# A change to a kernel

A Trainium2 kernel in raw Bass. Each change is traced through the code before it is run; then its result is given, and at the end why.

## The inputs

The reference program's inputs, by name, type and shape:

~~~text
x: float32 [2, 2048, 512]
cond_8: float32 [2, 8]
L0_cond_weight: float32 [8, 512, 512]
L0_cond_mask: float32 [512, 512]
L0_cond_bias: float32 [512]
L0_ffn_w_gate: float32 [2048, 512]
L0_ffn_w_up: float32 [2048, 512]
L0_ffn_w_down: float32 [512, 2048]
~~~

## The kernel

This version passes the check below. Parts that the changes do not touch are left out, as marked.

~~~python
from contextlib import ExitStack
import concourse.bass as bass
from concourse import mybir
F32 = mybir.dt.float32
BF16 = mybir.dt.bfloat16
F16 = mybir.dt.float16
ALU = mybir.AluOpType
ACT = mybir.ActivationFunctionType
AX = mybir.AxisListType
P = 128
BATCH, SEQ, HID, INNER, G = 2, 2048, 512, 2048, 8
TILES = BATCH * SEQ // P
HALF = TILES // BATCH
KH = HID // P
CH = INNER // 512
# ... lines 16 to 21 left out
XSLOTS = 8
LATE = TILES - 2
# ... lines 24 to 31 left out
ROUND = 12582912.0
QMAX = 127.0
FLOOR = 1e-5
GATE, UP, MIX = 4, 0, 6
GA, GB, LAST = (4, 6, 0), (5, 7, 3), (6, 7, UP)
DOWN, UDOWN = 2, 3
GFIRST = 3
GROUPS = HALF - GFIRST
GSTEP = 2 * GFIRST
USTEP = 10
# ... lines 42 to 45 left out
NB = HID // 2
# ... lines 47 to 58 left out
KB = KI // 2
QBUF = 4
LOOP = range(3, 7)
def build(nc, xT, x, y_col, wcond, mask, bias, w_gate, w_up, w_down, out):
    with ExitStack() as ctx:
        def sb(name, shape, dt):
            return ctx.enter_context(nc.sbuf_tensor(name, shape, dt))
        def sem(name):
            return ctx.enter_context(nc.semaphore(name))
        tern_gate = sb("tern_gate", [P, CH, KH, 512], F16)
        tern_up = sb("tern_up", [P, CH, KH, 512], F16)
# ... lines 70 to 81 left out
        prod = area[:, 0:4096].rearrange("p (b n) -> p b n", b=2)
        qsum = area[:, 4096:6144].bitcast(F16).rearrange("p (i k n) -> p i k n", i=4, k=KB)
        q2 = area[:, 6144:7168].bitcast(F16)
# ... lines 85 to 95 left out
        ushared = post[:, 3584:4096]
# ... lines 97 to 101 left out
        bias_sb = sb("bias_sb", [P, HID], F32)
# ... lines 103 to 122 left out
        p_scale = sb("p_scale", [P, 2], F32)
# ... lines 124 to 130 left out
        ps = ctx.enter_context(nc.psum_tensor("ps", [P, 8, 512], F32))
        s_small = sem("s_small")
        s_bias = sem("s_bias")
        s_mask = [[sem(f"s_mask{b}_{k}") for k in range(KH)] for b in range(BATCH)]
        s_wc = [[sem(f"s_wc{k}_{i}") for i in range(4)] for k in range(KH)]
# ... lines 136 to 138 left out
        s_q2T = [sem(f"s_q2T{i}") for i in range(2)]
# ... lines 140 to 180 left out
        prod_ready = sem("prod_ready")
        part_ready = sem("part_ready")
        p_col = sem("p_col")
# ... lines 184 to 186 left out
        even_rounded = sem("even_rounded")
# ... lines 188 to 190 left out
        up_half_psum = sem("up_half_psum")
# ... lines 192 to 197 left out
        gc22_done = [sem(f"gc22_done{q}") for q in range(3)]
        gsilu_ready = [sem(f"gsilu_ready{q}") for q in range(2)]
# ... lines 200 to 210 left out
        q2_ready = [sem(f"q2_ready{i}") for i in range(2)]
        down_psum = sem("down_psum")
        result_ready = sem("result_ready")
# ... lines 214 to 220 stand in the diff
                   tern_down[:, :].rearrange("p (a k) n -> p a (k n)", a=PIECES).bitcast(BF16)]
        terns = [tern_gate[:, :].rearrange("p c k n -> p c (k n)"), tern_up[:, :].rearrange("p c k n -> p c (k n)"),
                 tern_down[:, :].rearrange("p (a k) n -> p a (k n)", a=PIECES)]
# ... lines 224 to 227 left out
        def _(sp):
# ... lines 229 to 254 left out
            sp.dma_start(bias_sb[:, :], bias.partition_broadcast(P)).then_inc(s_bias, 16)
# ... lines 256 to 269 left out
            sp.wait_ge(mix_psum, 2 * KH)
# ... lines 271 to 300 left out
            def transpose_q2(t):
                if t >= QBUF:
                    sp.wait_ge(down_psum, 7 * ((t - QBUF) // 2 + 1))
                for half in range(2):
                    sp.wait_ge(q2_ready[half], t + 1)
                    sp.dma_start_transpose(q2T[:, t % QBUF, KB * half:KB * half + KB, :],
                                           q2[:, 1024 * half:1024 * half + 1024]).then_inc(s_q2T[half], 16)
            def store(t):
                par = t % 2
                sp.wait_ge(result_ready, t + 1)
                sp.dma_start(out[t], result[:, par]).then_inc(s_store[par], 16)
                if t + 2 < LATE:
                    sp.dma_start(x_res[:, par], x[t + 2]).then_inc(s_xres[par], 16)
# ... lines 314 to 323 stand in the diff
                if s == 4:
                    for q in range(QSLOTS):
                        sp.wait_ge(s_qT[q], 16 * (TILES // QSLOTS))
                    for i in range(2):
                        sp.dma_start(x_tail[:, i], x[LATE + i]).then_inc(s_xtail, 16)
            transpose_q2(TILES - 1)
            store(LATE - 2)
            sp.wait_ge(last_ready, 1)
            sp.dma_start(out[LATE], h_sb[:, 0]).then_inc(s_last, 16)
            for half in range(2):
                cut = slice(NB * half, NB * half + NB)
                sp.wait_ge(last_ready, 2 + half)
                sp.dma_start(out[LATE + 1][:, cut], h_sb[:, 1, cut]).then_inc(s_last, 16)
# ... lines 337 to 340 left out
        def _(pool):
# ... lines 342 to 346 left out
            def combine_gate(q):
                combos, done = gcombo[q], gcombo_ready[q]
                pool.wait_ge(tern_done, PIECES)
                pool.wait_ge(cond_psum, LATE - 2 if q == 0 else LATE)
# ... lines 351 to 359 left out
            def combine_cond(b):
# ... lines 361 to 363 left out
                pool.wait_ge((w_bot0_ready, w_bot1_ready)[b], KH)
# ... lines 365 to 370 left out
            def apply_mask(k):
                pool.wait_ge(half_merged, 2 * k + 2)
                pool.wait_ge(s_mask[1][k], 16)
                nc.gpsimd.tensor_tensor(w_bot[:, 1, k], w_bot[:, 1, k], mask_sb[:, 1, k], ALU.mult).then_inc(w_bot1_ready, 1)
# ... lines 375 to 425 left out
            def unit_of(t):
                pool.wait_ge(p_col, 3 * t + 1)
                nc.gpsimd.tensor_scalar(out_unit[:, t:t + 1], p_max[:, t % 2:t % 2 + 1], up_step[:, t:t + 1], w_mean[:, 2:3],
                                        ALU.mult, ALU.mult).then_inc(unit_done, 1)
            def finish_first(j):
# ... lines 431 to 433 left out
                nc.gpsimd.tensor_tensor(result[:, 0], result[:, 0], x_res[:, 0], ALU.add).then_inc(result_ready, 1)
            def scale_c22(j):
                pool.wait_ge(c22_done, j + 1)
                nc.gpsimd.tensor_scalar(result[:, 1, NB:HID], result[:, 1, NB:HID], out_unit[:, 2 * j + 1:2 * j + 2], 1.0,
                                        ALU.mult, ALU.mult).then_inc(c22_scaled, 1)
            def finish_second(j):
# ... lines 440 to 442 left out
                nc.gpsimd.tensor_tensor(result[:, 1], result[:, 1], x_res[:, 1], ALU.add).then_inc(result_ready, 1)
            def add_tiles(g, i):
                t0, t1, b = GSTEP + 2 * g, GSTEP + 2 * g + 1, g % 2
                a11, a12, a21, a22 = qT[:, t0, 0:2], qT[:, t0, 2:4], qT[:, t1, 0:2], qT[:, t1, 2:4]
                if i == 0:
                    if g == 0:
                        pool.wait_ge(cond_psum, TILES)
                        for q in range(QSLOTS):
                            pool.wait_ge(s_qT[q], 16 * ((LATE - 1 - q) // QSLOTS + 1))
                    if g == GROUPS - 1:
                        for q in range(QSLOTS):
                            pool.wait_ge(s_qT[q], 16 * (TILES // QSLOTS))
# ... lines 455 to 461 left out
                in0, in1, op = ((a21, a22, ALU.add), (gsum[:, b, 0], a11, ALU.subtract), (a11, a21, ALU.subtract),
                                (a12, gsum[:, b, 1], ALU.subtract))[i]
                nc.gpsimd.tensor_tensor(gsum[:, b, i], in0, in1, op).then_inc(gsum_ready, 1)
            def combine_up(k):
                b11, b12, b21, b22 = tern_up[:, 0, k], tern_up[:, 2, k], tern_up[:, 0, 2 + k], tern_up[:, 2, 2 + k]
                if k == 0:
                    pool.wait_ge(prod_ready, 4 * GSTEP)
# ... lines 469 to 478 left out
                pool.wait_ge(down_psum, 7 * j - 2)
                nc.gpsimd.tensor_tensor(qsum[:, 3], q2T[:, b0, KB:KI], qsum[:, 1], ALU.subtract).then_inc(sum3_ready, 1)
            def second_sum(j):
# ... lines 482 to 505 stand in the diff
            for t in range(USTEP - 1):
                if t % 2 == 0:
                    if GSTEP - 2 <= t:
# ... lines 509 to 521 left out
                    combine_up(t - GSTEP)
                unit_of(t)
                if t == 1:
                    combine_gate(1)
# ... lines 526 to 534 stand in the diff
                finish_second((t - 5) // 2)
                unit_of(t)
                second_sum((t - 3) // 2)
                if t + 1 < TILES - 2:
                    add_tiles((t - GSTEP + 3) // 2, 0)
                    add_tiles((t - GSTEP + 3) // 2, 1)
# ... lines 541 to 548 stand in the diff
            finish_first(PAIRS - 1)
            scale_c22(PAIRS - 1)
            finish_second(PAIRS - 1)
        @block.scalar
        def _(act):
            def abs_sum_piece(m, a):
                act.wait_ge(s_raw[m][a], 16)
                if m == 2 and a == 0:
                    act.wait_ge(w_bot1_ready, KH)
# ... lines 558 to 560 left out
            def cond_convert(t):
# ... lines 562 to 564 left out
                nc.scalar.activation(q_sb[:, q], h_sb[:, slot], ACT.Copy, bias=-ROUND).then_inc(q_ready, 1)
            def cond_round(t):
                slot = t % HSLOTS
                act.wait_ge(h_col, 3 * t + 3)
                nc.scalar.activation(h_sb[:, slot], h_sb[:, slot], ACT.Copy, bias=ROUND, scale=h_inv[:, slot:slot + 1]
# ... lines 570 to 572 left out
            def seed_bias(r):
# ... lines 574 to 578 left out
                nc.scalar.activation(ps[:, pair_banks(r)[1], 0:NB], bias_sb[:, 0:NB], ACT.Copy).then_inc(cond_seeded, 1)
            def copy_first(r):
# ... lines 581 to 584 left out
                nc.scalar.activation(ps[:, b0, 0:NB], ps[:, b1, 0:NB], ACT.Copy).then_inc(cond_copied, 1)
            def scale_down(a):
                act.wait_ge(mean_step, 9)
                nc.scalar.activation(raws[2][:, a], raws[2][:, a], ACT.Copy, bias=ROUND, scale=w_inv[:, 2:3]).then_inc(scaled_down, 1)
            def pair_round(r, i):
# ... lines 590 to 592 left out
                nc.scalar.activation(h_sb[:, t % HSLOTS], ps[:, pair_banks(r)[i]], ACT.Copy, bias=ROUND, scale=h_inv[:, c:c + 1]
# ... lines 594 to 600 left out
            def silu_chunk(s, i):
# ... lines 602 to 605 left out
                if n >= 2:
                    act.wait_ge(prod_ready, n - 1)
                bank = (GATE, GATE + 1)[i % 2] if s < GSTEP - 1 else GB[i % 2]
                nc.scalar.activation(silu[:, n % 2], ps[:, bank], ACT.Silu, scale=unit_column(s)).then_inc(silu_ready, 1)
            def copy_gshared(g, q):
                act.wait_ge(group_psum[q], 7 * g + 1)
                if g > 0:
                    act.wait_ge(gc22_done[q], g)
                nc.scalar.activation(gshared[:, q], ps[:, GA[q]], ACT.Copy).then_inc(gshared_copied[q], 1)
            def copy_ushared(n):
                act.wait_ge(group_psum[2], 7 * n + 1)
                if n > 0:
                    act.wait_ge(gc22_done[2], n)
# ... lines 619 to 625 stand in the diff
                if g == 0:
                    act.wait_ge(silu_ready, 4 * GSTEP)
                nc.scalar.activation(ps[:, GB[q]], ps[:, GA[q]], ACT.Copy).then_inc(gseed_copied[q], 1)
            def silu_block(g, q, i):
# ... lines 630 to 634 left out
                else:
                    act.wait_ge(gc22_done[q], g + 1)
                if g > 0 or i >= 2:
                    act.wait_ge(prod_ready, 4 * s + q + (-3, -1, 1, 3)[i])
                source = (ps[:, GB[q]], ps[:, GB[q]], ps[:, GA[q]], gc22[:, q])[i]
                nc.scalar.activation(gsilu[:, q, i % 2], source, ACT.Silu, scale=unit_column(s + i // 2)
                                     ).then_inc(gsilu_ready[q], 1)
            def round_tile(t, par):
# ... lines 643 to 652 stand in the diff
                else:
                    act.wait_ge(last_rounded, half + 1)
                if t > 0:
                    act.wait_ge(s_q2T[half], 16 * t)
                nc.scalar.activation(q2[:, 1024 * half:1024 * half + 1024], prod[:, par, 1024 * half:1024 * half + 1024],
                                     ACT.Copy, bias=-ROUND).then_inc(q2_ready[half], 1)
            def copy_shared(j):
# ... lines 660 to 662 left out
                bank, cut = down_places(j)[1]
                nc.scalar.activation(shared, ps[:, bank, cut], ACT.Copy).then_inc(shared_copied, 1)
            def copy_seed(j):
                act.wait_ge(down_psum, 7 * j + 2)
                act.wait_ge(shared_copied, j + 1)
                (abank, acut), (bank, cut) = down_places(j)
                nc.scalar.activation(ps[:, bank, cut], ps[:, abank, acut], ACT.Copy).then_inc(seed_copied, 1)
            def scale_c11(j):
# ... lines 671 to 674 left out
                bank, cut = down_places(j)[1]
                nc.scalar.activation(result[:, 0, 0:NB], ps[:, bank, cut], ACT.Copy, scale=out_unit[:, 2 * j:2 * j + 1]
                                     ).then_inc(c11_out, 1)
            def scale_c12(j):
# ... lines 679 to 682 left out
                bank, cut = down_places(j)[1]
                nc.scalar.activation(result[:, 0, NB:HID], ps[:, bank, cut], ACT.Copy, scale=out_unit[:, 2 * j:2 * j + 1]
# ... lines 685 to 731 left out
            def even_step(s):
# ... lines 733 to 744 left out
                if g is not None:
                    convert(s - 2, 0, 1)
# ... lines 747 to 754 left out
                if s > 0:
                    convert(s - 1, 1, 0)
                if j is not None:
                    scale_c12(j)
                if s > 0:
                    convert(s - 1, 1, 1)
                if g is None:
                    silu_chunk(s, 3)
                if s == 2:
                    cond_round(LATE + 1)
# ... lines 765 to 776 left out
                copy_useed(nxt - UFIRST)
                copy_seed(j)
            def last_step():
                for i in (2, 3):
# ... lines 781 to 787 stand in the diff
                j, g = (s - 4) // 2, (s - GSTEP) // 2
                for q in range(2):
                    silu_block(g, q, 0)
                round_tile(s - 1, 1)
                scale_c11(j)
                for q in range(2):
                    silu_block(g, q, 1)
                convert(s - 1, 1, 0)
                convert(s - 1, 1, 1)
                scale_c12(j)
            for i in range(4):
                nc.scalar.dma_start(wc[:, 0, 2 * i:2 * i + 2], wcond[0, :, 2 * i:2 * i + 2]).then_inc(s_wc[0][i], 16)
            act.wait_ge(s_small, 16)
            nc.scalar.activation(warm[:, :], y_sb[:, 0:1], ACT.Silu)
            act.wait_ge(half_ready, 1)
            for k in range(KH):
                act.wait_ge(mix_psum, 2 * k + 1)
                for b in range(BATCH):
                    nc.scalar.activation(w_bot[:, b, k], ps[:, MIX], ACT.Copy, scale=half_on[:, b:b + 1]
# ... lines 807 to 858 left out
            act.wait_ge(result_ready, LATE)
            nc.scalar.dma_start(out[LATE - 1], result[:, 1]).then_inc(s_store[1], 16)
        @block.vector
        def _(dve):
            def mix_weights():
# ... lines 864 to 866 left out
                nc.vector.tensor_reduce(half_on[:, :], ident[:, :].rearrange("p (c h m) -> p h c m", h=2, m=T16), AX.XY,
                                        ALU.add).then_inc(half_ready, 1)
# ... lines 869 to 874 left out
            def merge_halves(k):
                for b in range(BATCH):
                    dve.wait_ge(mix_psum, 2 * k + 2)
                    dve.wait_ge(half_copied, 2 * k + b + 1)
                    nc.vector.scalar_tensor_tensor(out=w_bot[:, b, k], in0=ps[:, MIX + 1], scalar=half_on[:, 1 - b:2 - b],
                                                   in1=w_bot[:, b, k], op0=ALU.mult, op1=ALU.add).then_inc(half_merged, 1)
                    if b == 0:
                        apply_mask(k)
            def apply_mask(k):
                dve.wait_ge(half_merged, 2 * k + 1)
                dve.wait_ge(s_mask[0][k], 16)
                nc.vector.tensor_tensor(w_bot[:, 0, k], w_bot[:, 0, k], mask_sb[:, 0, k], ALU.mult).then_inc(w_bot0_ready, 1)
            def weight_mean(m):
                dve.wait_ge(abs_all_done, m + 1)
                nc.vector.tensor_reduce(w_mean[:, 3:4], ps[:, SUM_BANK[m], 0:PIECES], AX.X, ALU.add).then_inc(mean_step, 1)
# ... lines 890 to 894 left out
            def ternary_piece(m, a):
# ... lines 896 to 900 left out
                nc.vector.tensor_scalar(terns[m][:, a], raws[m][:, a], -ROUND, 1.0, ALU.add, ALU.min).then_inc(clipped, 1)
                dve.wait_ge(clipped, n + 1)
                nc.vector.tensor_scalar(terns[m][:, a], terns[m][:, a], -1.0, None, ALU.max).then_inc(tern_done, 1)
            def cond_tile(t):
# ... lines 905 to 908 left out
                nc.vector.tensor_tensor(h_sb[:, slot], ps[:, cond_bank(t)], bias_sb[:, :], ALU.add).then_inc(h_ready, 1)
# ... lines 910 to 921 left out
            def pair_share(r):
                dve.wait_ge(bias_diff_ready, 1)
                if r == PAIR0:
                    dve.wait_ge(w_bot1_ready, KH)
# ... lines 926 to 928 left out
            def pair_seed(r):
# ... lines 930 to 932 left out
                nc.vector.tensor_tensor(ps[:, b0, NB:HID], ps[:, b1, 0:NB], pair_shared(r), ALU.add).then_inc(cond_summed, 1)
            def pair_c22(r):
# ... lines 935 to 937 left out
                nc.vector.tensor_tensor(ps[:, b1, NB:HID], ps[:, b1, 0:NB], pair_shared(r), ALU.add).then_inc(cond_c22, 1)
            def pair_largest(r):
# ... lines 940 to 946 left out
                for i in range(2):
                    nc.vector.tensor_scalar(h_unit[:, 2 * r + i:2 * r + i + 1], h_max[:, c + i:c + i + 1], FLOOR, 1.0 / QMAX,
                                            ALU.max, ALU.mult).then_inc(h_col, 1)
                dve.wait_ge(h_col, 6 * r + 4)
                nc.vector.reciprocal(h_inv[:, c:c + 2], h_unit[:, 2 * r:2 * r + 2]).then_inc(h_col, 2)
            def unit_step(half, i):
                cut = slice(HALF * half, HALF * half + HALF)
# ... lines 954 to 961 left out
                if i == 2:
                    dve.wait_ge(units_ready, 4 * half + 2)
                    nc.vector.reciprocal(step_inv[:, cut], up_step[:, cut]).then_inc(units_ready, 1)
# ... lines 965 to 970 left out
            def add_blocks(j, i, b0, b1):
# ... lines 972 to 974 left out
                if i == 0:
                    for half in range(2):
                        dve.wait_ge(s_q2T[half], 32 * j + 32)
# ... lines 978 to 981 left out
                in0, in1, op = ((a21, a22, ALU.add), (qsum[:, 0], a11, ALU.subtract), (a11, a21, ALU.subtract),
# ... lines 983 to 985 left out
            def sum_seed(j):
# ... lines 987 to 989 left out
                bank, cut = down_places(j)[1]
                nc.vector.tensor_tensor(ps[:, bank, cut], ps[:, DOWN, 0:NB], shared, ALU.add).then_inc(seed_summed, 1)
            def sum_c22(j):
# ... lines 993 to 996 left out
                nc.vector.tensor_tensor(result[:, 1, NB:HID], ps[:, DOWN, 0:NB], shared, ALU.add).then_inc(c22_done, 1)
            def finish_last(i, c=None):
# ... lines 999 to 1002 left out
                dve.wait_ge(unit_done, TILES)
                nc.vector.scalar_tensor_tensor(out=h_sb[:, i, lo:hi], in0=ps[:, bank, 0:hi - lo], scalar=column(out_unit, LATE + i),
                                               in1=x_tail[:, i, lo:hi], op0=ALU.mult, op1=ALU.add).then_inc(last_ready, 1)
            def product(s, par, i, g=None, n=None):
# ... lines 1007 to 1009 left out
                else:
                    dve.wait_ge(gsilu_ready[i % 2], 4 * g + 2 * par + i // 2 + 1)
                    source = gsilu[:, i % 2, i // 2]
                up = ps[:, GB[2] if isinstance(s, int) and s == USTEP - 1 and i == 2 else UP + i % 2]
                if n is None:
                    dve.wait_ge(up_psum, 4 * s + i + 1)
                elif i % 2 == 1:
                    dve.wait_ge(up_half_psum, 2 * s + i // 2 + 1 - 2 * USTEP)
                    if isinstance(s, int) and s == TILES - 1 and i == 3:
# ... lines 1019 to 1025 stand in the diff
                if i % 2 == 0 and not (isinstance(s, int) and s < 2):
                    dve.wait_ge(q2_ready[i // 2], s - 1)
                nc.vector.tensor_tensor(prod[:, par, 512 * i:512 * i + 512], up, source, ALU.mult
                                        ).then_inc(prod_ready, 1)
            def sum_gseed(g, q):
                dve.wait_ge(group_psum[q], 7 * g + 4)
                dve.wait_ge(gshared_copied[q], g + 1)
                dve.wait_ge(gsilu_ready[q], 4 * g + 1)
                nc.vector.tensor_tensor(ps[:, GB[q]], ps[:, GA[q]], gshared[:, q], ALU.add).then_inc(gseed_summed[q], 1)
            def sum_gc22(g, q):
                first = isinstance(g, int) and g == 0
                dve.wait_ge(group_psum[q], 7 * g + 5)
                if not first:
                    dve.wait_ge(gsilu_ready[q], 4 * g)
                nc.vector.tensor_tensor(gc22[:, q], ps[:, GA[q]], gshared[:, q], ALU.add).then_inc(gc22_done[q], 1)
            def sum_useed(n):
                dve.wait_ge(group_psum[2], 7 * n + 4)
                dve.wait_ge(gshared_copied[2], n + 1)
                dve.wait_ge(prod_ready, 8 * n + 4 * USTEP + 1)
# ... lines 1045 to 1051 stand in the diff
                                        ).then_inc(part_ready, 2)
            def largest(s, par, i, lo, hi):
                dve.wait_ge(prod_ready, 4 * s + hi)
                nc.vector.tensor_reduce(p_part[:, par, i:i + 1], prod[:, par, 512 * lo:512 * hi], AX.X, ALU.max,
                                        apply_absolute_value=True).then_inc(part_ready, 1)
            def step(s, par, late=None, j=None, b0=0, g=None):
# ... lines 1058 to 1065 left out
                last = isinstance(s, int) and s == TILES - 1
# ... lines 1067 to 1072 left out
                if j is not None and par == 1:
                    add_blocks(j, 1, b0, b1)
                    if not (isinstance(s, int) and s == USTEP - 1):
# ... lines 1076 to 1093 left out
            def half_step(s, par, j, b0, g, n):
                last = isinstance(s, int) and s == TILES - 1
# ... lines 1096 to 1107 left out
                if par == 1:
                    add_blocks(j, 1, b0, b0 + 1)
                else:
                    sum_seed(j)
# ... lines 1112 to 1120 stand in the diff
                if par == 0:
                    sum_c22(j)
                    largest(s, par, 1, 2, 4)
                elif last:
# ... lines 1125 to 1128 left out
            def find_scale(s, par, two=True):
# ... lines 1130 to 1132 left out
                nc.vector.tensor_scalar(p_max[:, par:par + 1], p_part[:, par, 0:1], p_part[:, par, 1:2] if two else column(p_floor, s),
                                        column(p_floor, s), ALU.max, ALU.max).then_inc(p_col, 1)
                dve.wait_ge(p_col, 3 * s + 1)
                nc.vector.reciprocal(p_inv[:, par:par + 1], p_max[:, par:par + 1]).then_inc(p_col, 1)
                dve.wait_ge(p_col, 3 * s + 2)
                nc.vector.tensor_scalar(p_scale[:, par:par + 1], p_inv[:, par:par + 1], QMAX, None, ALU.mult
                                        ).then_inc(p_col, 1)
            def round_last():
                dve.wait_ge(p_col, 3 * TILES)
                for half in range(2):
                    cut = prod[:, 1, 1024 * half:1024 * half + 1024]
                    nc.vector.tensor_scalar(cut, cut, p_scale[:, 1:2], ROUND, ALU.mult, ALU.add).then_inc(last_rounded, 1)
            mix_weights()
            for k in range(KH):
# ... lines 1147 to 1180 left out
            step(1, 1, LATE)
            step(2, 0, LATE + 1)
            step(3, 1, j=0, b0=0)
            for s in range(4, USTEP):
                step(s, s % 2, j=(s - 4 + s % 2) // 2, b0=(s - 4 + s % 2) % QBUF,
                     g=(s - GSTEP) // 2 if s >= GSTEP else None)
                if s < 8:
                    unit_step(1, s - 4)
                if s == 7:
                    dve.wait_ge(units_ready, 8)
            for s in range(USTEP, 4 * LOOP[0]):
                half_step(s, s % 2, (s - 4 + s % 2) // 2, (s - 4 + s % 2) % QBUF, (s - GSTEP) // 2, (s - USTEP) // 2)
            with dve.Fori(LOOP[0], LOOP[-1] + 1, 1) as u:
                half_step(4 * u, 0, 2 * u - 2, 0, 2 * u - GFIRST, 2 * u - USTEP // 2)
                half_step(4 * u + 1, 1, 2 * u - 1, 2, 2 * u - GFIRST, 2 * u - USTEP // 2)
                half_step(4 * u + 2, 0, 2 * u - 1, 2, 2 * u + 1 - GFIRST, 2 * u + 1 - USTEP // 2)
                half_step(4 * u + 3, 1, 2 * u, 0, 2 * u + 1 - GFIRST, 2 * u + 1 - USTEP // 2)
            for s in range(4 * LOOP[-1] + 4, TILES):
                half_step(s, s % 2, (s - 4 + s % 2) // 2, (s - 4 + s % 2) % QBUF, (s - GSTEP) // 2, (s - USTEP) // 2)
            round_last()
            add_blocks(PAIRS - 1, 3, (LATE - 2) % QBUF, (LATE - 1) % QBUF)
            sum_seed(PAIRS - 1)
            add_blocks(PAIRS - 1, 2, (LATE - 2) % QBUF, (LATE - 1) % QBUF)
# ... lines 1204 to 1208 left out
        def _(pe):
            def cond_products(t, ks):
                for k in ks:
                    ins = nc.tensor.matmul(ps[:, cond_bank(t)], xT_sb[:, t % XSLOTS, k], w_bot[:, t // HALF, k],
                                           start=(k == 0), stop=(k == KH - 1))
                    if k == KH - 1:
                        ins.then_inc(cond_psum, 1)
            def mix_products(k):
# ... lines 1217 to 1219 left out
                for half in range(2):
                    for c in range(4):
                        if half == 0:
                            pe.wait_ge(s_wc[k][c], 16)
                        ins = nc.tensor.matmul(ps[32 * c:32 * c + 32, MIX + half], mix_w[:, T16 * half:T16 * half + 32],
                                               wc[:, k, 2 * c + half], start=True, stop=True)
                    ins.then_inc(mix_psum, 1)
# ... lines 1227 to 1232 left out
            def tile_of(t, k):
                return qT[:, t, k] if isinstance(t, int) else qT[:, bass.ds(t, 1), k].rearrange("p a n -> p (a n)")
            def gate_chunk(s, i):
# ... lines 1236 to 1238 left out
                if s == GSTEP - 1:
                    bank = GB[i % 2]
                    if i == 0:
                        pe.wait_ge(silu_ready, 4 * s)
                    if i == 1:
                        pe.wait_ge(h_ready, tiles_read(TILES - 1))
                for k in range(KH):
                    ins = nc.tensor.matmul(ps[:, bank], tile_of(s, k), tern_gate[:, i, k], start=(k == 0), stop=(k == KH - 1))
                ins.then_inc(gate_psum, 1)
            def up_chunk(s, i):
                if not (isinstance(s, int) and s == 0 and i < 2):
                    pe.wait_ge(prod_ready, 4 * s + i - 1)
                bank = UP + i % 2
                if isinstance(s, int) and s == USTEP - 1 and i == 2:
                    bank = GB[2]
                    pe.wait_ge(c12_out, UDOWN)
                for k in range(KH):
                    ins = nc.tensor.matmul(ps[:, bank], tile_of(s, k), tern_up[:, i, k], start=(k == 0), stop=(k == KH - 1))
                ins.then_inc(up_psum, 1)
            def half_chunk(s, i):
                final = isinstance(s, int) and s == TILES - 1 and i == 3
                pe.wait_ge(prod_ready, 4 * s - 1 if final else 4 * s + i - 1)
                for k in range(KH):
                    ins = nc.tensor.matmul(ps[:, GB[2] if final else UP + 1], tile_of(s, k), tern_up[:, i, k], start=(k == 0), stop=(k == KH - 1))
                ins.then_inc(up_half_psum, 1)
            def chunk(s, i):
                gate_chunk(s, i)
                up_chunk(s, i)
            def group_product(g, q, i, t0, b):
                n = g if q < 2 else g - UFIRST
                first = isinstance(n, int) and n == 0
                if i == 0:
                    if q == 2:
                        if first:
                            pe.wait_ge(ucombo_ready, 8)
                        pe.wait_ge(prod_ready, 4 * t0 - 3)
                    elif first:
                        pe.wait_ge(gcombo_ready[q], 8)
                        pe.wait_ge(h_ready, tiles_read(TILES - 1))
                        pe.wait_ge(silu_ready, 4 * GSTEP - 4)
                    else:
                        pe.wait_ge(gsilu_ready[q], 4 * g - 1)
# ... lines 1281 to 1286 left out
                if i == 6:
                    pe.wait_ge(gc22_done[q], n + 1)
                if i in (0, 3, 4, 5):
                    pe.wait_ge(gsum_ready, 4 * g + (1, 0, 0, 2, 4, 3)[i])
                bank = (GA, GA, GB, GA, GA, GB, GA)[i][q]
                for k in range(2):
                    if i in (1, 2, 6):
                        tile = tile_of(t0 + (1 if i == 6 else 0), k + (0 if i == 1 else 2))
# ... lines 1295 to 1299 left out
                    else:
                        weight = (ucombo[0][:, k], tern_up[:, 0, k], tern_up[:, 0, 2 + k], ucombo[1][:, k], ucombo[2][:, k],
                                  tern_up[:, 2, 2 + k], ucombo[3][:, k])[i]
                    ins = nc.tensor.matmul(ps[:, bank], tile, weight, start=(i < 2 and k == 0), stop=(k == 1),
                                           skip_group_check=(i >= 2))
                ins.then_inc(group_psum[q], 1)
            def down_product(j, i, b0, b1):
# ... lines 1307 to 1313 left out
                if i == 0 and isinstance(j, int) and j == PAIRS - 1:
                    pe.wait_ge(gsilu_ready[0], 4 * GROUPS - 2)
# ... lines 1316 to 1325 left out
                if i in (1, 2):
                    pe.wait_ge(s_q2T[i - 1], 32 * j + 16)
                if i == 6:
                    pe.wait_ge(s_q2T[1], 32 * j + 32)
# ... lines 1330 to 1335 left out
                bank, cut = down_places(j)[(1, 0, 1, 0, 1, 0, 0)[i]]
                for k in range(KB):
# ... lines 1338 to 1341 left out
                    ins = nc.tensor.matmul(ps[:, bank, cut], tile, weight, start=(i < (2 if apart(j) else 1) and k == 0), stop=(k == KB - 1),
                                           skip_group_check=(i >= (2 if apart(j) else 1)))
                ins.then_inc(down_psum, 1)
            def down_plain(t, half):
                pe.wait_ge(s_q2T[half], 16 * t + 16)
                for k in range(KB * half, KB * half + KB):
                    ins = nc.tensor.matmul(ps[:, LAST[0]], q2T[:, t % QBUF, k], tern_down[:, k], start=(k == 0),
                                           stop=(k == KI - 1))
                if half == 1:
                    ins.then_inc(plain_psum, 1)
            def down_cut(t, half, c):
                pe.wait_ge(s_q2T[half], 16 * t + 16)
                if half == 0 and c == 0:
                    pe.wait_ge(prod_ready, 4 * TILES)
                for k in range(KB * half, KB * half + KB):
                    ins = nc.tensor.matmul(ps[:, LAST[1 + c], 0:NB], q2T[:, t % QBUF, k],
                                           tern_down[:, k, NB * c:NB * c + NB], start=(k == 0), stop=(k == KI - 1))
                if half == 1:
                    ins.then_inc(plain_psum, 1)
# ... lines 1361 to 1377 left out
            def pair_product(r, i):
# ... lines 1379 to 1404 left out
                for k in range(2):
# ... lines 1406 to 1409 left out
                    ins = nc.tensor.matmul(place, tile, weight, start=(i == 0 and k == 0), stop=(k == 1),
# ... lines 1411 to 1417 left out
                if i == 4:
                    ins.then_inc(cond_u3, 1)
                if i == 6:
                    ins.then_inc(cond_psum, 2)
            for t in range(EARLY, SEEDED):
                pe.wait_ge(s_xT[t % XSLOTS], 16 * (t // XSLOTS + 1))
                if t == MIX:
                    pe.wait_ge(half_copied, 2 * KH)
                if t == MIX + 1:
                    pe.wait_ge(half_merged, 2 * KH)
                cond_products(t, range(KH))
            for r in range(PAIR0, PAIR_END):
                if r == HALF // 2:
                    pe.wait_ge(w_bot1_ready, KH)
# ... lines 1432 to 1446 left out
            for s in range(3):
                if s < 2:
                    pe.wait_ge(s_qT[s], 16)
                else:
                    for q in range(QSLOTS):
                        pe.wait_ge(s_qT[q], 16 * ((LATE - 1 - q) // QSLOTS + 1))
                if s == 0:
                    pe.wait_ge(tern_done, PIECES)
                    pe.wait_ge(h_rounded, LATE - 4)
# ... lines 1456 to 1460 left out
                    pe.wait_ge(h_rounded, LATE - 2)
# ... lines 1462 to 1475 left out
            pe.wait_ge(h_rounded, LATE)
# ... lines 1477 to 1536 left out
            step(3, 1, 0, 0, None, 0)
            for s in range(4, USTEP):
                g = (s - GSTEP) // 2
                step(s, s % 2, (s - 4 + s % 2) // 2, (s - 4 + s % 2) % QBUF, g if s >= GSTEP - 1 else None, g % 2)
            for s in range(USTEP, 4 * LOOP[0]):
                g = (s - GSTEP) // 2
                (even_half_step, odd_half_step)[s % 2](s, (s - 4 + s % 2) // 2, (s - 4 + s % 2) % QBUF, g, g % 2)
            with pe.Fori(LOOP[0], LOOP[-1] + 1, 1) as u:
                even_half_step(4 * u, 2 * u - 2, 0, 2 * u - GFIRST, GFIRST % 2)
                odd_half_step(4 * u + 1, 2 * u - 1, 2, 2 * u - GFIRST, GFIRST % 2)
                even_half_step(4 * u + 2, 2 * u - 1, 2, 2 * u + 1 - GFIRST, 1 - GFIRST % 2)
                odd_half_step(4 * u + 3, 2 * u, 0, 2 * u + 1 - GFIRST, 1 - GFIRST % 2)
            for q in range(QSLOTS):
                pe.wait_ge(s_qT[q], 16 * (TILES // QSLOTS))
            for s in range(4 * LOOP[-1] + 4, TILES):
                g = (s - GSTEP) // 2
                (even_half_step, odd_half_step)[s % 2](s, (s - 4 + s % 2) // 2, (s - 4 + s % 2) % QBUF,
                                                       g if s < TILES - 1 else None, g % 2)
            b0 = (LATE - 2) % QBUF
            down_product(PAIRS - 1, 2, b0, b0 + 1)
            down_product(PAIRS - 1, 3, b0, b0 + 1)
            for half in range(2):
                down_plain(LATE, half)
            down_product(PAIRS - 1, 4, b0, b0 + 1)
            down_product(PAIRS - 1, 5, b0, b0 + 1)
            for c in range(2):
                down_cut(LATE + 1, 0, c)
            down_product(PAIRS - 1, 6, b0, b0 + 1)
            for c in range(2):
                down_cut(LATE + 1, 1, c)
def kernel(x, cond_8, L0_cond_weight, L0_cond_mask, L0_cond_bias, L0_ffn_w_gate, L0_ffn_w_up, L0_ffn_w_down):
# ... lines 1568 to 1573 left out
    tiles = x.reshape(TILES, P, HID)
    swap = np.arange(P) ^ T16
    xT = tiles.reshape(TILES, P, KH, P).transpose(0, 3, 2, 1)
    xT = np.concatenate([xT[:HALF], xT[HALF:][:, swap]])
    mask = np.asarray(L0_cond_mask).reshape(HID, KH, P).transpose(2, 1, 0)
# ... lines 1579 to 1595 left out
~~~

## The check

Each version is built for the chip and then run in the instruction-level simulator with its race detector on. The run must end, and the outputs must be finite and agree with the reference within bounds. A version can fail by a data race, a semaphore race, a deadlock, NaN or inf, wrong values, a read of memory that it has not written, or a refusal by the build. The simulator fills memory that was never written with NaN and refuses most reads of bytes that still belong to an earlier tile. The race detector takes semaphore waits and drains, with what follows from them, as order. Queue order serves between TensorE's matmuls and transposes, except in the row-tile case below; on another engine it does not order a compute instruction's write after an earlier compute instruction's read, whatever the distance. It also counts as data races, when nothing orders them, two engines on one PSUM bank and 32-partition quadrant, reads included; two matmuls from different row tiles of one tiling mode into one bank and quadrant; and two Pool instructions in which different Q7 cores both read or both write the same 16 partitions, the cores being counted from each operand's start partition. A wait on an engine's compute instruction covers its earlier compute instructions. Most reads of SBUF or PSUM bytes last written under another tensor's name are refused, padding included.

## Change 1, to the kernel above

~~~diff
--- before.py
+++ after.py
@@ -214,7 +214,6 @@
         plain_psum = sem("plain_psum")
         last_ready = sem("last_ready")
         last_rounded = sem("last_rounded")
-        tail_rounded = sem("tail_rounded")
         raws = [raw_a, raw_b, raw_a]
         abs_out = [tern_gate[:, :].rearrange("p c k n -> p c (k n)").bitcast(BF16),
                    tern_up[:, :].rearrange("p c k n -> p c (k n)").bitcast(BF16),
@@ -314,10 +313,10 @@
             for s in range(1, TILES):
                 if s % 2 == 1 and s >= 5:
                     store(s - 5)
-                    if s == TILES - 1:
+                    if s >= USTEP - 1:
                         transpose_q2(s - 1)
                     store(s - 4)
-                if s < TILES - 1:
+                if s % 2 == 0 or s < USTEP - 1:
                     transpose_q2(s - 1)
                 if s in (2, 3):
                     transpose_q(LATE + s - 2)
@@ -482,24 +481,12 @@
                 b0 = 2 * j % QBUF
                 pool.wait_ge(down_psum, 7 * j - 1)
                 nc.gpsimd.tensor_tensor(qsum[:, 2], q2T[:, b0, 0:KB], q2T[:, b0 + 1, 0:KB], ALU.subtract).then_inc(sum2_ready, 1)
-            def round_even(t):
+            def round_half(t, half):
                 pool.wait_ge(p_col, 3 * t + 3)
-                nc.gpsimd.tensor_scalar(prod[:, 0], prod[:, 0], p_scale[:, 0:1], ROUND, ALU.mult, ALU.add).then_inc(even_rounded, 1)
-            def convert_even(t):
-                pool.wait_ge(even_rounded, (t - USTEP) // 2 + 2)
-                for half in range(2):
-                    cut = slice(1024 * half, 1024 * half + 1024)
-                    pool.wait_ge(s_q2T[half], 16 * t)
-                    nc.gpsimd.tensor_scalar(q2[:, cut], prod[:, 0, cut], -ROUND, 1.0, ALU.add, ALU.mult).then_inc(q2_ready[half], 1)
-            def round_first_half(t):
-                pool.wait_ge(p_col, 3 * t + 3)
-                cut = prod[:, 0, 0:1024]
+                cut = prod[:, 0, 1024 * half:1024 * half + 1024]
                 nc.gpsimd.tensor_scalar(cut, cut, p_scale[:, 0:1], ROUND, ALU.mult, ALU.add).then_inc(even_rounded, 1)
             def convert_half(t, half):
-                if half == 0:
-                    pool.wait_ge(even_rounded, (t - USTEP) // 2 + 2)
-                else:
-                    pool.wait_ge(tail_rounded, 1)
+                pool.wait_ge(even_rounded, t - USTEP + 3 + half)
                 pool.wait_ge(s_q2T[half], 16 * t)
                 cut = slice(1024 * half, 1024 * half + 1024)
                 nc.gpsimd.tensor_scalar(q2[:, cut], prod[:, 0, cut], -ROUND, 1.0, ALU.add, ALU.mult).then_inc(q2_ready[half], 1)
@@ -526,9 +513,10 @@
                 if t == 2:
                     combine_gate(0)
             for t in range(USTEP - 1, TILES - 1, 2):
-                round_even(t - 1)
+                for half in range(2):
+                    round_half(t - 1, half)
+                    convert_half(t - 1, half)
                 scale_c22((t - 5) // 2)
-                convert_even(t - 1)
                 add_tiles((t - GSTEP + 1) // 2, 3)
                 add_tiles((t - GSTEP + 1) // 2, 2)
                 third_sum((t - 3) // 2)
@@ -541,8 +529,8 @@
                 finish_first((t - 3) // 2)
                 unit_of(t + 1)
             scale_c22(PAIRS - 2)
-            round_first_half(LATE)
             for half in range(2):
+                round_half(LATE, half)
                 convert_half(LATE, half)
             finish_second(PAIRS - 2)
             unit_of(TILES - 1)
@@ -619,7 +607,7 @@
                 nc.scalar.activation(ushared, ps[:, GA[2]], ACT.Copy).then_inc(gshared_copied[2], 1)
             def copy_useed(n):
                 act.wait_ge(group_psum[2], 7 * n + 2)
-                act.wait_ge(prod_ready, 4 * (USTEP - 1) + 3 if n == 0 else 4 * (USTEP + 2 * n - 2) + 3)
+                act.wait_ge(prod_ready, 4 * (USTEP + 2 * n - 1) + 3)
                 nc.scalar.activation(ps[:, GB[2]], ps[:, GA[2]], ACT.Copy).then_inc(gseed_copied[2], 1)
             def copy_gseed(g, q):
                 act.wait_ge(group_psum[q], 7 * g + 2)
@@ -643,10 +631,6 @@
                 act.wait_ge(p_col, 3 * t + 3)
                 nc.scalar.activation(prod[:, par], prod[:, par], ACT.Copy, bias=ROUND, scale=p_scale[:, par:par + 1]
                                      ).then_inc(p_rounded, 1)
-            def round_half(t, half):
-                act.wait_ge(p_col, 3 * t + 3)
-                cut = prod[:, t % 2, 1024 * half:1024 * half + 1024]
-                nc.scalar.activation(cut, cut, ACT.Copy, bias=ROUND, scale=p_scale[:, t % 2:t % 2 + 1]).then_inc(tail_rounded, 1)
             def convert(t, par, half):
                 if t < TILES - 1:
                     act.wait_ge(p_rounded, t + 1 if t < USTEP - 2 else USTEP - 2 + (t - USTEP + 3) // 2)
@@ -781,7 +765,6 @@
                     for q in range(2):
                         silu_block(GROUPS - 1, q, i)
                 scale_c21(PAIRS - 2)
-                round_half(LATE, 1)
                 copy_shared(PAIRS - 1)
                 copy_seed(PAIRS - 1)
             def even_half_step(s):
@@ -1019,7 +1002,7 @@
                         up = ps[:, GB[2]]
                 elif i == 2 and par == 1:
                     dve.wait_ge(gc22_done[2], n + 1)
-                    up = bias_sb[:, :]
+                    up = ps[:, GB[2]]
                 else:
                     dve.wait_ge(group_psum[2], 7 * n + (3, 7, 6)[i + par])
                     up = ps[:, (GB, GA)[par][2]]
@@ -1045,7 +1028,8 @@
                 nc.vector.tensor_tensor(ps[:, GB[2]], ps[:, GA[2]], ushared, ALU.add).then_inc(gseed_summed[2], 1)
             def sum_uc22(n):
                 dve.wait_ge(group_psum[2], 7 * n + 5)
-                nc.vector.tensor_tensor(bias_sb[:, :], ps[:, GA[2]], ushared, ALU.add).then_inc(gc22_done[2], 1)
+                dve.wait_ge(prod_ready, 8 * n + 4 * USTEP + 3)
+                nc.vector.tensor_tensor(ps[:, GB[2]], ps[:, GA[2]], ushared, ALU.add).then_inc(gc22_done[2], 1)
             def largest_of_all(s, par):
                 dve.wait_ge(prod_ready, 4 * s + 4)
                 nc.vector.tensor_reduce(p_part[:, par, 0:1], prod[:, par], AX.X, ALU.max, apply_absolute_value=True
@@ -1112,9 +1096,10 @@
                     for q in range(2):
                         sum_gc22(g, q)
                     largest(s, par, 0, 0, 2)
-                    sum_uc22(n)
                 if not last:
                     product(s, par, 2, g, n)
+                if par == 0:
+                    sum_uc22(n)
                 if last:
                     largest(s, par, 0, 0, 3)
                 product(s, par, 3, g, n)
~~~

### Trace

1. Hunks, in order.
 - Semaphore `tail_rounded` is dropped.
 - SP: for odd s >= 9, `transpose_q2(s - 1)` moves between `store(s - 5)` and `store(s - 4)`. Before, this held for s = 31 only.
 - Pool: `round_even`, `convert_even` and `round_first_half` become `round_half(t, half)`, and `convert_half` waits on `even_rounded` at `t - USTEP + 3 + half`. Buffers: `prod[:, 0]`, `q2`.
 - Pool main loop: round and convert per half, both before `scale_c22`. The tail for LATE does the same.
 - ACT `copy_useed`: the `prod_ready` threshold is now `4 * (USTEP + 2 * n - 1) + 3` for all n.
 - ACT: `round_half` and its call in `last_step` go.
 - DVE `product`: i == 2, par == 1 reads `ps[:, GB[2]]` (bank 3) instead of `bias_sb`.
 - DVE `sum_uc22`: it writes bank 3, with an added wait `prod_ready >= 8n + 43`.
 - DVE `half_step`: `sum_uc22(n)` moves behind `product(s, par, 2, g, n)`.

2. `even_rounded` counts. The loop has t = 9, 11, ..., 29, so tiles 8, 10, ..., 28: 11 tiles, 22 increments. Tile 8 waits for 8 - 10 + 3 + half = 1, 2. Tile 10 waits for 3, 4. Tile 28 waits for 21, 22. LATE = 30 waits for 23, 24, and its two rounds are increments 23 and 24. Each convert therefore waits for its own half's round, and the counts match.

3. Do the split rounds race with DVE? `round_half` waits `p_col >= 3t + 3`, which follows the maximum over all of `prod[:, 0]`. The next writer of a half is product(t + 2, i), whose even chunks wait `q2_ready[i // 2] >= s - 1`, the convert of that half of tile t. For tile 10, half 1: product(12, 2) waits `q2_ready[1] >= 11`. The convert follows the round through its wait. Chunks 1 and 3 follow on the same engine behind chunks 0 and 2, and `q2_ready` covers them.

4. Is `q2` overwritten too early? `convert_half` keeps `pool.wait_ge(s_q2T[half], 16 * t)`, so transposes 0..t-1 of that half have landed. That also covers their read. The removed ACT round leaves no waiter on `tail_rounded` in the printed lines.

5. Can the SP order lock? At s = 9: store(4) needs `result_ready` 5, which finish_first(2) gives one Pool round earlier. transpose_q2(8) needs converts that now stand at the head of Pool round t = 9. Its `down_psum >= 21` is pair 2, issued by steps 7 to 9. store(5) needs finish_second(2), later in that round. Pool's convert of tile 8 needs transposes up to tile 7, issued at s = 8. At s = 31, transpose_q2(30) already stood between the stores. No cycle is visible.

6. Bank 3 in the first group, n = 0, tiles 10 and 11. Group product 1 ends in bank 0 (`GA[2]`) and `copy_useed(0)` seeds bank 3 after `prod_ready` 39, product(9, 2), which read bank 3. Group product 2 adds C11, read by product(10, 0), count 41. `sum_useed` waits for 41 and reseeds. Group product 5 adds C12, read by product(10, 2) at `group_psum` 6, count 43. `sum_uc22(0)` waits for 43 and writes C22 there. The PE has finished its bank-3 write, since product(10, 2) waited for group count 6. product(11, 2) waits `gc22_done[2] >= 1` and reads it, count 47. `copy_useed(1)` waits 4 * (10 + 2 - 1) + 3 = 47. The new constant is exactly the needed one.

7. Does the late `sum_uc22` lock the PE? Group product 6 waits `gc22_done[2] >= n + 1`, so now also for product(s, 2). That needs group product 5, issued earlier, half_chunk(s, 1) and the second gate silu. ACT's `silu_block(g, q, 1)` follows `scale_c11(j)`. The order inside `even_half_step` on the PE is left out. DVE already stood at `sum_seed(j)` before the old `sum_uc22`, so the pair's fourth down product was not behind group product 6. The position of gate group product 5 for q = 0, 1 is not shown, and this stays open without counting as a finding.

8. Who else writes bank 3? `half_chunk` does:
 `final = isinstance(s, int) and s == TILES - 1 and i == 3`
 `pe.wait_ge(prod_ready, 4 * s - 1 if final else 4 * s + i - 1)`
 with destination `GB[2] if final`. For s = 31 the wait is 4 * 31 - 1 = 123, which is product(30, 2), the read of C12. In the old version that was the last use of bank 3, because C22 sat in `bias_sb`.

9. Now follow C22 of the last group, n = (31 - 10) // 2 = 10. `sum_uc22(10)` waits `prod_ready >= 80 + 40 + 3 = 123` and writes bank 3. product(31, 2) has par 1 and i = 2, so it reads `ps[:, GB[2]]` and raises `prod_ready` to 127. The final chunk requires 123 only. The same value releases both the DVE write of C22 and the PE's matmul with `start=(k == 0)` into the same bank.

10. Does another wait close it? Group product 6 waits `gc22_done[2] >= 11`; if it stands first in the PE's queue it orders the DVE write before the final chunk, but not the later read. half_chunk(31, 1) waits for 124, product(31, 0). Neither reaches 127. Printed waits at 128 are in `down_cut`, behind the step. The product(31, 3) that reads the final chunk comes after product(31, 2) on DVE, but that orders DVE alone and does not hold back the PE's write. The body of `odd_half_step` is left out, so a hidden wait cannot be excluded, but the chunk's own printed wait is the one that named bank 3's release, and it was not changed.

11. Consequence: the matmul of tile 31, chunk 3 may write bank 3 while product(31, 2) still has to read C22. The Trainium skill's PSUM page states that a TensorE write and a VectorE read on one bank and quadrant need a semaphore between them. The race detector counts both the bank conflict and the overwrite. If the overwrite lands first, tile 31's values are also wrong, but the unordered pair is met with it.

12. Weighing. Rounding halves, the SP order and `copy_useed` close. A lock in the unseen PE order is possible but unsupported. The bank-3 reuse in the last step has a printed wait four counts short (123 against 127). The forecast is a data race on PSUM bank 3 between the final up chunk and the last C22.

Verdict before the run: it fails with a data race (chance of passing: 10 in 100).

### Result

The version failed with a data race.

~~~text
PsumBankConflict: PSUM bank conflict (core 0): DVE READ(ps) and the earlier PE WRITE(ps) both use PSUM bank 3, partitions 0-31, and nothing orders them: the earlier instruction is PE instruction #1963 and engine DVE is only synchronized with PE instructions through #1951.
Prior Instruction I-5948 :  PE Matmult out=[dt.float32@ps_set+1536:[[4096, 128], [1, 512]]] in=[dt.float16@tern_up_set+7680:[[8192, 128], [1, 512]], dt.float16@qT_set+16256:[[16384, 128], [1, 128]]] start_tensor_calc=False stop_tensor_calc=True tile_size=(128, 128) tile_position=(0, 0)  update:S[up_half_psum]++1
Current Instruction I-3813 : DVE TensorTensor wait:S[q2_ready1]>=30 out=[dt.float32@wc_set+11264:[[16384, 128], [1, 512]]] in=[dt.float32@ps_set+1536:[[4096, 128], [1, 512]], dt.float32@xT_sb_set+2560:[[4096, 128], [1, 512]]] op=AluOpType.mult  update:S[prod_ready]++1
~~~

## Trying a fix

Steps 8 to 11 found it: PE #1963, the `up_half_psum` matmul on bank 3, is tile 31's final chunk, released at 123, while DVE's read is product(31, 2), count 127. A repair must hold the final chunk until 127; its own wait names that release.

~~~diff
--- before.py
+++ after.py
@@ -1243,5 +1243,5 @@
             def half_chunk(s, i):
                 final = isinstance(s, int) and s == TILES - 1 and i == 3
-                pe.wait_ge(prod_ready, 4 * s - 1 if final else 4 * s + i - 1)
+                pe.wait_ge(prod_ready, 4 * s + 3 if final else 4 * s + i - 1)
                 for k in range(KH):
                     ins = nc.tensor.matmul(ps[:, GB[2] if final else UP + 1], tile_of(s, k), tern_up[:, i, k], start=(k == 0), stop=(k == KH - 1))
~~~

For s = 31 the threshold becomes 127, raised by product(31, 2), so C22 is read before the final chunk writes bank 3. The new risk is a deadlock, since step 31 on the PE is partly left out. The message speaks against it: DVE was ordered only behind PE #1951, well before this chunk. product(31, 3) alone needs the chunk. A fault hidden in the tail behind it remains possible, but its other printed counts agree. Chance of passing: 87 in 100.

The patched version passed the check.

The patched version passed: step 31 ran to its end, so the longer wait locks nothing. It holds the final chunk, and the matmuls queued behind it, until product(31, 2) has read C22. The patch cures the fault; it was not run on a chip. The "must" of the try is too strict: by the printed lines, bank `UP + 1` behind 126, as for the other half chunks, with `product(31, 3)` reading that bank, was another place to mend; it is untested. No hunk of the change was tested alone.

## Why change 1 failed

The deciding rule is the check's: two engines on one PSUM bank and quadrant need an order. The PSUM page agrees and reports collisions as hardware errors with wrong data. Before the change, C22 lay in `bias_sb`, in SBUF, so C12 was the last value read from bank 3 before the final chunk, and the old wait sufficed. A chip would be harmed: by the code alone, the `start` matmul can replace C22 before it is read (not run).

The trace in hindsight. The forecast was right, and by the true cause. Steps 8 and 9 decided it.

Step 10 is false in one place: "half_chunk(31, 1) waits for 124, product(31, 0)". Count 124 is `product(30, 3)` (4 * 30 + 4); `product(31, 0)` makes 125. The conclusion that neither reaches 127 stands.

Step 1 is false in one place as well: it puts the rounds and converts before `scale_c22` and says that the tail for LATE does the same. The tail works per half too, but `scale_c22(PAIRS - 2)` stands ahead of its rounds and converts. The forecast does not rest on this.

Steps 7 and 10 leaned on the unseen half-step bodies. The message settles both in part: the run got as far as `product(31, 2)`, so no lock stopped it earlier, and no hidden wait ordered the pair. The patched version ran to its end as well.

To carry over. When a change parks a value in a PSUM bank that used to be free by then, list every later writer of the bank, the special last-trip ones included, and check that its own wait, or an earlier one on its engine, orders it after the new last reader.
